# A change to a kernel

A Trainium2 kernel in raw Bass. Each change is traced through the code before it is run; then its result is given, and at the end why.

## The inputs

The reference program's inputs, by name, type and shape:

~~~text
L0_attn_x: float32 [32, 256, 128]
L0_attn_wq: float32 [128, 1024]
L0_attn_wk_down: float32 [128, 64]
L0_attn_wv_down: float32 [128, 64]
L0_attn_wk_up: float32 [32, 128]
L0_attn_wv_up: float32 [32, 128]
L0_attn_wo: float32 [1024, 128]
L0_ffn_switch_w: float32 [128, 8]
L0_ffn_switch_b: float32 [8]
L0_ffn_w1: float32 [8, 128, 512]
L0_ffn_b1: float32 [8, 512]
L0_ffn_w2: float32 [8, 512, 128]
L0_ffn_b2: float32 [8, 128]
L1_attn_w_qkv: float32 [384, 128]
L1_attn_w_out: float32 [128, 128]
L1_attn_b_out: float32 [128]
L1_ffn_w_gate: int32 [384, 128]
L1_ffn_w_up: int32 [384, 128]
L1_ffn_w_down: int32 [128, 384]
L2_attn_ln_gamma: float32 [128]
L2_attn_ln_beta: float32 [128]
L2_attn_W_in: float32 [128, 512]
L2_attn_b_in: float32 [512]
L2_attn_conv_w: float32 [256, 3]
L2_attn_conv_b: float32 [256]
L2_attn_W_delta: float32 [256, 256]
L2_attn_b_delta: float32 [256]
L2_attn_W_out: float32 [256, 128]
L2_attn_b_out: float32 [128]
L2_ffn_W1: float32 [8, 512, 128]
L2_ffn_b1: float32 [8, 512]
L2_ffn_W2: float32 [8, 128, 512]
L2_ffn_b2: float32 [8, 128]
L3_attn_w_in: float32 [256, 128]
L3_attn_b_in: float32 [256]
L3_attn_w_a: float32 [128, 1, 32]
L3_attn_b_a: float32 [128]
L3_attn_w_b: float32 [128, 1, 32]
L3_attn_b_b: float32 [128]
L3_attn_w_out: float32 [128, 256]
L3_attn_b_out: float32 [128]
L3_ffn_wqkv: float32 [2, 128, 1536]
L3_ffn_q_scale: float32 [2, 64]
L3_ffn_k_scale: float32 [2, 64]
L3_ffn_wo: float32 [2, 512, 128]
L3_ffn_ln_g: float32 [2, 128]
L3_ffn_ln_b: float32 [2, 128]
L3_ffn_w1: float32 [2, 128, 682]
L3_ffn_b1: float32 [2, 682]
L3_ffn_w2: float32 [2, 341, 128]
L3_ffn_b2: float32 [2, 128]
~~~

## The kernel

This version passes the check below. Parts that the changes do not touch are left out, as marked.

~~~python
import itertools
from contextlib import ExitStack
from dataclasses import dataclass
import numpy as np
import concourse.bass as bass
from concourse import mybir
F32 = mybir.dt.float32
I32 = mybir.dt.int32
U32 = mybir.dt.uint32
BF16 = mybir.dt.bfloat16
ALU = mybir.AluOpType
ACT = mybir.ActivationFunctionType
AX = mybir.AxisListType
P = 128
B, T = 32, 256
# ... lines 16 to 22 left out
HEADS, N_KV, LAT = 8, 2, 32
# ... lines 24 to 36 left out
        self.inc = (sem, by)
    def at(self, i, n=0):
        first = self.base + (n + 1) * self.by
        return (self.sem, i * (self.per * self.by) + first)
# ... lines 41 to 53 left out
COMPUTE = [
    "mean", "centered", "squared", "variance", "deviation", "logged", "scaled", "normed", "copied",
    "projected", "freed_act", "freed_dve", "scores", "masked", "rowmax", "exps", "turned", "turned_sb",
    "mixed", "rowsum", "widened", "attended", "table", "sumsq", "rnorm", "straight", "crossed", "rotated", "unit",
    "up", "act_a", "act_b", "gated", "down", "silu", "weighed", "added", "prep", "prep_sb",
    "m1", "m2", "m3", "m4", "v1", "v2", "v3", "v4", "v5", "v6", "v7", "v8", "v9", "a1", "a2", "a3",
    "a4", "g1", "g2", "g3", "g4", "g5", "t_add", "first",
    "spread", "spread_sb", "q_ps", "q_sb", "k_ps", "k_sb", "v_ps", "v_sb", "o_ps", "o_sb",
    "v_mixed", "rawmax", "qt_ps", "qt_sb", "kt_ps", "kt_sb", "ot_ps", "ot_sb",
# ... lines 63 to 99 left out
        ps = ctx.enter_context(nc.psum_tensor("banks", [P, 8, C], F32))
# ... lines 101 to 127 left out
    views, at = [], 0
# ... lines 129 to 136 left out
    S = STEPS
# ... lines 138 to 148 left out
    S = STEPS
# ... lines 150 to 182 left out
def layer_norm(nc, ps, m, src, dst, ahead=(), clear=()):
    S, W = STEPS, 4
# ... lines 185 to 241 left out
def norm_pair(nc, ps, m, src, dst, dst2, gb):
    S, R, W = STEPS, 2 * ROUNDS, 4
    with ExitStack() as mem:
# ... lines 245 to 250 left out
        def out_free(c):
            return S["normed" if c % 2 == 0 else "added"].at(0, c // 2)
        with Stage(1, mean=R, squared=R, variance=R, logged=R, deviation=R, centered=R, scaled=R, copied=R, normed=R // 2,
                   added=R // 2, m1=R, m2=R, m3=R, a1=R, a2=R, a3=R, g1=R), nc.Block() as block:
            @block.tensor
            def _(pe):
                for n in range(R + 5):
# ... lines 258 to 264 left out
                    if 0 <= n - 2 < R:
# ... lines 266 to 271 left out
                        mm.then_inc(*S["copied"].inc)
# ... lines 273 to 281 left out
            def _(dve):
                for n in range(R + 4):
# ... lines 284 to 307 left out
                    if n % 2 == 0 and 0 <= n - 3 < R:
                        c = n - 3
                        dve.wait_ge(*S["copied"].at(0, c))
                        dve.tensor_copy(dst[:, tokens(c)], ps[:, 3 + c % 2]).then_inc(*S["added"].inc)
            @block.scalar
            def _(act):
                act.preload_act_table_set("natural_log_exp_and_others")
                for n in range(R + 6):
# ... lines 316 to 320 left out
                    if 0 <= n - 1 < R:
                        c = n - 1
                        act.wait_ge(*S["centered"].at(0, c))
                        if c >= 3:
                            act.wait_ge(*S["copied"].at(0, c - 3))
# ... lines 326 to 336 left out
                    if n % 2 == 1 and 0 <= n - 3 < R:
                        c = n - 3
                        act.wait_ge(*S["copied"].at(0, c))
                        act.activation(dst[:, tokens(c)], ps[:, 3 + c % 2], ACT.Copy).then_inc(*S["normed"].inc)
# ... lines 341 to 358 left out
def shift_in(pool, dst, src, i, u, width, free, parts=2, first=None):
    S = STEPS
# ... lines 361 to 364 left out
        at = (i * (parts * width) + u * width if first is None else first) + b * T
        pool.tensor_copy(dst[0:64, b, :], src[0:64, bass.ds(at, T)])
        last = pool.tensor_copy(dst[64:128, b, 1:T], src[64:128, bass.ds(at, T - 1)])
    last.then_inc(*S["copied"].inc)
# ... lines 369 to 410 left out
    S, R = STEPS, ROUNDS * 2
# ... lines 412 to 414 left out
        both, sb, zeros = buf("ident_switch", P, P + EXPERTS), buf("switch_b", P, EXPERTS), buf("zero_rows", P, 8, P)
# ... lines 416 to 532 left out
def latent_attention(nc, ps, m, w, first_pair, pairs, move, weights):
    S = STEPS
    W = 3 * P
    with ExitStack() as mem:
# ... lines 537 to 544 left out
        def here(i, n, per):
            return there(i, n, per, pairs)
        def pe_scores(pe, i, j):
            u, c, s = j % 8 // 4, j % 4 // 2, j % 2
            pe.wait_ge(*S["exps"].at(i, j - 2))
            if j % 4 == 0:
                pe.wait_ge(*S["k_sb"].at(i, j // 4))
                pe.wait_ge(*S["q_sb"].at(i, j // 4))
# ... lines 553 to 562 left out
                    mm = pe.matmul(bank(ps, b0 + e, 3, P)[64 * h:64 * h + 64, ::2], one[rows, rows],
                                   hide[rows, h:h + 1].to_broadcast([64, 2, P]), start=False, stop=True)
            mm.then_inc(*S["scores"].inc)
        def pe_turn(pe, i, j):
            pe.wait_ge(*S["exps"].at(i, j))
            pe.wait_ge(*S["turned_sb"].at(i, j - 1))
            for e in range(2):
                for k in range(3):
                    mm = pe.transpose(ps[:, 4 + e, k * P:(k + 1) * P], pr[:, j % 2, e, k * P:(k + 1) * P], m["ident"][:])
            mm.then_inc(*S["turned"].inc)
        def pe_mix(pe, i, g):
            u, c = g % 4 // 2, g % 2
            pe.wait_ge(*S["turned_sb"].at(i, 2 * g + 1))
            pe.wait_ge(*S["v_sb"].at(i, g // 2))
            if c == 0:
                pe.wait_ge(*S["attended"].at(i, g // 2 - 1))
            for kb in range(2):
                for r in range(4):
                    mm = pe.matmul(ps[32 * r:32 * r + 32, 6, c * T + kb * P:(c + 1) * T], v[:, u, kb, c * LAT:(c + 1) * LAT],
                                   pt[:, (2 * g + r // 2) % 4, r % 2, kb * T:T + kb * P], start=(kb == 0), stop=(kb == 1))
            mm.then_inc(*S["mixed"].inc)
        def pe_spread(pe, i, n):
            pe.wait_ge(*S["widened"].at(i, n))
            if here(i, n + 2, 2):
                pe.wait_ge(*S["k_sb"].at(i, n + 2))
            for c in range(2):
                for qb in range(2):
                    mm = pe.transpose(ps[:, 7, (2 * c + qb) * P:(2 * c + qb + 1) * P],
                                      wide[:, qb, c * P:(c + 1) * P], m["ident"][:])
            mm.then_inc(*S["spread"].inc)
        def pe_project(pe, i, n, w, name):
            for c in range(2):
                mm = pe.matmul(ps[:, 7, c * T:(c + 1) * T], w(c), xf[:, n % 2], start=True, stop=True)
            mm.then_inc(*S[name].inc)
        def pe_out(pe, i, n):
            pe.wait_ge(*S["attended"].at(i, n))
            for c in range(2):
                mm = pe.matmul(ps[:, 7, 0:T], wv[:, c], ot[:, c], start=(c == 0), stop=(c == 1))
            mm.then_inc(*S["o_ps"].inc)
        def pe_v(pe, i, n):
            for tb in range(2):
                mm = pe.matmul(ps[:, 7, T + tb * 64:T + (tb + 1) * 64], xf[:, n % 2, tb * P:(tb + 1) * P], wvd[:],
                               start=True, stop=True)
            mm.then_inc(*S["v_ps"].inc)
        names = dict(copied=2, scores=8, rowmax=8, exps=8, turned=8, turned_sb=8, mixed=4, rowsum=2, widened=2, spread=2,
                     spread_sb=2, attended=2, q_ps=2, q_sb=2, k_ps=2, k_sb=2, v_ps=2, v_sb=2, o_ps=2, o_sb=2)
        with Stage(pairs, **names), Stage(1, moved0=TOK), nc.Block() as block:
            @block.tensor
            def _(pe):
# ... lines 612 to 623 stand in the diff
                            pe.wait_ge(*S["k_sb"].at(i, u + 1))
                            pe.wait_ge(*S["spread_sb"].at(i, u - 1))
                            pe_project(pe, i, u + 1, lambda c: wq[:, c], "q_ps")
                        if at == 2:
                            if here(i, u + 1, 2):
                                pe.wait_ge(*S["q_sb"].at(i, u + 1))
                            if here(i, u - 1, 2):
                                pe_out(pe, i, u - 1)
                            if here(i, u + 1, 2):
                                pe_v(pe, i, u + 1)
                        if at == 3 and here(i, u + 2, 2):
                            pe.wait_ge(*S["o_sb"].at(i, u - 1))
                            pe.wait_ge(*S["v_sb"].at(i, u + 1))
                            pe.wait_ge(*S["copied"].at(i, u + 2))
                            pe_project(pe, i, u + 2, lambda c: wk[:, c].rearrange("p r l -> p (r l)"), "k_ps")
                written_out(pairs, 1, 1, body)
            @block.gpsimd
            def _(pool):
                tiles = iter(range(TOK))
                for i in range(-1, pairs + 1):
                    for u in range(2):
                        if here(i, u - 1, 2):
                            pool.wait_ge(*S["rowsum"].at(i, u - 1))
                            pool.wait_ge(*S["spread"].at(i, u - 2))
                            pool.tensor_copy(wide[:].rearrange("p q (h l) -> p (q h) l", l=LAT),
                                             rs[:].rearrange("p q h -> p (q h)").unsqueeze(2)
                                             .to_broadcast([P, 2 * HEADS, LAT])).then_inc(*S["widened"].inc)
                        if here(i, u + 2, 2):
                            at = (i * 2 + 2 * first_pair + u + 2) * T
                            pool.wait_ge(*S["v_ps"].at(i, u))
                            pool.tensor_copy(xf[:, u], m["xn"][:, at:at + T]).then_inc(*S["copied"].inc)
                        if here(i, u, 2):
                            for t in itertools.islice(tiles, TOK // (2 * pairs) - 1):
                                move(pool, t)
                            if here(i, u + 1, 2):
                                pool.wait_ge(*S["q_sb"].at(i, u + 1))
                            move(pool, next(tiles))
                pool.wait_ge(*S["moved0"].at(0, TOK - 1))
            @block.sync
            def _(sp):
                for dst, src in weights:
                    sp.dma_start(dst, src).then_inc(S["loaded"].sem, 16)
                sp.wait_ge(S["loaded"].sem, S["loaded"].base + 16 * len(weights))
            @block.scalar
            def _(act):
                act.preload_act_table_set("exp_and_others")
                def exps(i, j):
                    u, c, s = j % 8 // 4, j % 4 // 2, j % 2
                    act.wait_ge(*S["rowmax"].at(i, j))
# ... lines 673 to 682 left out
                def body(i):
                    for t in range(8):
# ... lines 685 to 687 left out
                        if at == 0 and here(i, u - 1, 2):
                            act.wait_ge(*S["spread"].at(i, u - 1))
                            act.wait_ge(*S["attended"].at(i, u - 2))
                            act.activation(rt[:], ps[:, 7], ACT.Copy).then_inc(*S["spread_sb"].inc)
                        if at == 1 and here(i, u + 1, 2):
                            act.wait_ge(*S["q_ps"].at(i, u + 1))
                            act.wait_ge(*S["scores"].at(i, 4 * u - 1))
                            act.activation(qt[:, 1 - u], bank(ps, 7, 2, T), ACT.Copy).then_inc(*S["q_sb"].inc)
                        if at == 2:
                            if here(i, u - 1, 2):
                                act.wait_ge(*S["o_ps"].at(i, u - 1))
                            if here(i, u + 1, 2):
                                act.wait_ge(*S["v_ps"].at(i, u + 1))
                                act.wait_ge(*S["mixed"].at(i, 2 * u - 1))
                                act.activation(v[:, 1 - u], ps[:, 7, T:T + P].rearrange("p (t l) -> p t l", t=2),
                                               ACT.Copy).then_inc(*S["v_sb"].inc)
                            if here(i, u - 1, 2):
                                act.wait_ge(S["first"].sem, PRIME)
                                act.activation(m["s"][:, bass.ds((i * 2 + 2 * first_pair + u - 1) * T, T)], ps[:, 7, 0:T], ACT.Copy)\
# ... lines 707 to 709 left out
            def _(dve):
# ... lines 711 to 717 left out
                def body(i):
                    for t in range(8):
# ... lines 720 to 724 left out
                        if at == 2 and here(i, u - 1, 2):
# ... lines 726 to 728 left out
                            dve.tensor_tensor(ot[:], bank(ps, 6, 2, T), rt[:].rearrange("p (c t) -> p c t", c=2), ALU.mult)\
                                .then_inc(*S["attended"].inc)
# ... lines 731 to 736 left out
                        if at == 3 and here(i, u + 2, 2):
                            dve.wait_ge(*S["k_ps"].at(i, u + 2))
                            dve.wait_ge(*S["scores"].at(i, t))
                            dve.tensor_copy(kt[:, u], bank(ps, 7, 2, T)).then_inc(*S["k_sb"].inc)
# ... lines 741 to 745 left out
    S = STEPS
# ... lines 747 to 752 left out
        before, ones = buf("before", P, P), buf("ones", P, E * TOK)
# ... lines 754 to 847 left out
def expert_tiles(nc, ps, m, r, up_w, down_w, bias2, sorted_x, sorted_y):
    S = STEPS
    G, LAG = TILES // 4, 2
    with ExitStack() as mem:
# ... lines 852 to 854 left out
        with Stage(1, turned=G, copied=G, up=TILES, gated=TILES, act_a=TILES, down=TILES, added=TILES, g1=TILES, g2=TILES,
                   fetched0=G // 3, fetched1=G // 3, fetched2=G // 3, stored0=G // 2, stored1=G // 2), nc.Block() as block:
            @block.sync
            def _(sp):
# ... lines 859 to 862 left out
                for g in range(G):
                    sp.wait_ge(*S["added"].at(0, 4 * g + 3))
# ... lines 865 to 871 left out
            def _(pe):
                def turn(g):
                    pe.wait_ge(*S[f"fetched{g % 3}"].at(0, g // 3))
                    pe.wait_ge(*S["copied"].at(0, g - 1))
# ... lines 876 to 879 left out
                for n in range(TILES + LAG):
                    if n < TILES:
                        pe.wait_ge(*S["g1"].at(0, n))
                        if n % 4 == 0:
                            pe.wait_ge(*S["copied"].at(0, n // 4))
# ... lines 885 to 890 left out
                    if d >= 0:
                        pe.wait_ge(*S["act_a"].at(0, d))
                        pe.wait_ge(*S["g2"].at(0, d))
                        pe.wait_ge(*S["added"].at(0, d - 2))
# ... lines 895 to 901 left out
            def _(pool):
                for n in range(TILES):
                    e = pool.value_load(r["tile"][0:1, n:n + 1], min_val=0, max_val=EXPERTS - 1)
                    pool.wait_ge(*S["added"].at(0, n - 4))
# ... lines 906 to 909 left out
            def _(act):
                act.preload_act_table_set("gelu_apprx_tanh_and_others")
                def take_w1(n):
# ... lines 913 to 915 left out
                    act.activation(w1[:, n % 2], up_w[:, bass.ds(e, 1), :].rearrange("p a b -> p (a b)"), ACT.Copy)\
# ... lines 917 to 924 left out
            def _(dve):
                def keep_turned(g):
                    dve.wait_ge(*S["turned"].at(0, g))
                    dve.wait_ge(*S["up"].at(0, 4 * (g - 1) - 1))
                    dve.tensor_copy(xt[:, g % 2], ps[:, 0]).then_inc(*S["copied"].inc)
                keep_turned(0)
                for n in range(TILES + LAG):
# ... lines 932 to 938 left out
                    if d >= 0:
# ... lines 940 to 942 left out
                        dve.tensor_tensor(ys[:, d // 4 % 2, d % 4], ps[:, 4 + d % 2, 0:P], w2[:, d % 4, FF0:], ALU.add)\
                            .then_inc(*S["added"].inc)
                    if n % 4 == 1 and n // 4 + 1 < G:
                        keep_turned(n // 4 + 1)
def gate_tokens(nc, ps, m, r, got):
    S, R = STEPS, ROUNDS * 2
    with ExitStack() as mem:
        gate = on_chip(nc, mem)("gate", P, 2, C)
        with Stage(R, silu=1, turned=1, weighed=1, added=1), nc.Block() as block:
# ... lines 952 to 968 left out
            def _(dve):
                for c in range(R + 1):
                    if c < R:
                        dve.wait_ge(*S["turned"].at(c, 0))
                        dve.wait_ge(*S["added"].at(c, -2))
                        dve.tensor_tensor(gate[:, c % 2], ps[:, c % 4], m["s"][:, c * C:(c + 1) * C], ALU.mult)\
                            .then_inc(*S["weighed"].inc)
                    if c >= 1:
                        x = m["x"][:, (c - 1) * C:c * C]
                        dve.wait_ge(*S["weighed"].at(c, -1))
                        dve.tensor_tensor(x, x, gate[:, (c - 1) % 2], ALU.add).then_inc(*S["added"].inc)
# ... lines 980 to 982 left out
def linear_attention(nc, ps, m, weights, ahead):
    S, R = STEPS, 2 * ROUNDS
    KV_AT, Q_AT, HEADS_AT, DEN_AT, OUT_AT = 0, 2, 3, 5, 6
    with ExitStack() as mem:
# ... lines 987 to 1001 left out
        with Stage(1, kv_ps=R, q_ps=R, k_exp=R, k_relu=R, v_sb=R, q_exp=R, q_relu=R, k_phi=R, q_phi=R, heads_ps=R,
# ... lines 1003 to 1022 left out
            def _(pe):
                def sum_heads(c):
                    pe.wait_ge(*S["k_phi"].at(0, c))
                    pe.wait_ge(*S["v_sb"].at(0, c))
# ... lines 1027 to 1033 left out
                def project(c):
                    pe.wait_ge(*S["weighed"].at(0, c))
                    pe.wait_ge(*S["o_sb"].at(0, c - 1))
                    pe.matmul(ps[:, OUT_AT], wout[:], y[:, c % 2], start=True, stop=True).then_inc(*S["o_ps"].inc)
                def key_value(c):
                    pe.wait_ge(*S["k_relu"].at(0, c - 1))
                    pe.wait_ge(*S["v_sb"].at(0, c - 1))
# ... lines 1041 to 1044 left out
                def query(c):
                    pe.wait_ge(*S["q_relu"].at(0, c - 1))
                    pe.matmul(ps[:, Q_AT], wq[:, 0:P], m["xn"][:, tokens(c)], start=True, stop=True).then_inc(*S["q_ps"].inc)
# ... lines 1048 to 1072 left out
            def _(act):
                act.preload_act_table_set("exp_and_others")
                act.wait_ge(S["g5"].sem, S["g5"].base + 3)
                def heads(c):
                    act.wait_ge(*S["heads_ps"].at(0, c))
                    act.wait_ge(*S["k_heads"].at(0, c - 2))
                    act.activation(ksum[:, c % 2], ps[:, HEADS_AT, 0:2 * (P + 1)].rearrange("p (b d) -> p b d", b=2)[:, :, P],
                                   ACT.Copy).then_inc(*S["k_sum"].inc)
                    act.wait_ge(*S["k_sum"].at(0, c))
                    act.wait_ge(*S["den_ps"].at(0, c - 2))
                    for b in range(2):
                        last = act.activation(kd[:, c % 2, b], blocks[:], ACT.Copy, scale=ksum[:, c % 2, b:b + 1])
                    last.then_inc(*S["k_heads"].inc)
                def out(c):
                    act.wait_ge(*S["o_ps"].at(0, c))
                    act.activation(m["s"][:, tokens(c)], ps[:, OUT_AT], ACT.Identity, bias=bout[:, 0:1])\
                        .then_inc(*S["o_sb"].inc)
                def features(c):
# ... lines 1091 to 1097 left out
                    act.activation(va[:, c % 2, :, 0:P].rearrange(pair, n=2), both[:, :, :, 1], ACT.Copy)\
                        .then_inc(*S["v_sb"].inc)
                    act.wait_ge(*S["q_ps"].at(0, c))
                    act.wait_ge(*S["q_phi"].at(0, c - 2))
                    act.activation(qe[:, c % 2], ps[:, Q_AT], ACT.Exp).then_inc(*S["q_exp"].inc)
                    act.activation(qr[:, c % 2], ps[:, Q_AT], ACT.Relu).then_inc(*S["q_relu"].inc)
# ... lines 1104 to 1150 left out
def integer_ffn(nc, ps, m, raw, ahead):
    S, R = STEPS, 2 * ROUNDS
    FT = HID1 // P
    OUT_AT = 4
    with ExitStack() as mem:
# ... lines 1156 to 1163 left out
        with Stage(1, prep=2, gate_ps=FT * R, up=FT * R, act_a=FT * R, gated=FT * R, down=FT * R, silu=R, weighed=R,
                   added=R), nc.Block() as block:
# ... lines 1166 to 1169 left out
            def _(pe):
                pe.wait_ge(*S["prep"].at(0, 1))
                for e, c, f in steps():
                    if e >= 0:
# ... lines 1174 to 1176 left out
                        pe.matmul(ps[:, OUT_AT + c % 2], w[:, 2, f * P:(f + 1) * P], hd[:, e % 3], start=(f == 0),
# ... lines 1178 to 1189 left out
            def _(act):
                act.preload_act_table_set("silu_and_others")
                def branch(c):
                    act.wait_ge(*S["down"].at(0, FT * c + FT - 1))
                    act.wait_ge(*S["added"].at(0, c - 2))
                    act.activation(gate[:, c % 2], ps[:, OUT_AT + c % 2], ACT.Silu).then_inc(*S["silu"].inc)
# ... lines 1196 to 1204 left out
            def _(dve):
# ... lines 1206 to 1208 left out
                def add(c):
# ... lines 1210 to 1213 left out
                    dve.tensor_tensor(m["x"][:, tokens(c)], m["x"][:, tokens(c)], gate[:, c % 2], ALU.add)\
                        .then_inc(*S["added"].inc)
# ... lines 1216 to 1238 left out
def scan_mixer(nc, ps, m, weights):
    S, R = STEPS, 2 * ROUNDS
    IT = INNER // P
    E = T + 1
    with ExitStack() as mem:
# ... lines 1244 to 1257 left out
        with Stage(1, prep=3, prep_sb=1, value_ps=R, high_ps=R, padded=R, tapped=R, convolved=R, value=2 * R, gate_ps=2 * R, gate=2 * R, delta_ps=2 * R, tanh=2 * R, delta=2 * R,
                   b_scan=2 * R, swept=2 * R, both=2 * R, fused=2 * R, o_ps=R, added=R), nc.Block() as block:
            @block.tensor
            def _(pe):
# ... lines 1262 to 1287 left out
                def project(c):
                    pe.wait_ge(*S["fused"].at(0, IT * c + 1))
                    pe.wait_ge(*S["added"].at(0, c - 2))
# ... lines 1291 to 1353 left out
            def _(dve):
# ... lines 1355 to 1371 left out
                def out(c):
                    dve.wait_ge(*S["o_ps"].at(0, c))
                    dve.scalar_tensor_tensor(m["s"][:, tokens(c)], ps[:, 6 + c % 2], bout[:, 0:1], m["xn"][:, tokens(c)],
                                             ALU.add, ALU.add).then_inc(*S["added"].inc)
# ... lines 1376 to 1412 left out
def grouped_ffn(nc, ps, m, a):
    S = STEPS
    R = GROUPS // 2
    IT = INTER // P
    with ExitStack() as mem:
# ... lines 1418 to 1422 left out
        with Stage(R, fetched0=4, fetched1=4, m1=2, v1=2, m2=4, silu=4, weighed=4, added=4), nc.Block() as block:
# ... lines 1424 to 1457 left out
            def _(act):
                act.preload_act_table_set("silu_and_others")
                for i in range(R):
                    for k in range(4):
                        act.wait_ge(*S["m2"].at(i, k))
                        act.wait_ge(*S["added"].at(i, k - 2))
# ... lines 1464 to 1466 left out
            def _(dve):
                for i in range(R):
# ... lines 1469 to 1473 left out
                    for k in range(4):
# ... lines 1475 to 1479 left out
                        dve.tensor_tensor(x, x, gate[:, k % 2], ALU.add).then_inc(*S["added"].inc)
# ... lines 1481 to 1504 left out
def conv_mixer(nc, ps, m, weights, ahead):
    S = STEPS
# ... lines 1507 to 1511 left out
    with ExitStack() as mem:
# ... lines 1513 to 1523 left out
        with Stage(R, m1=ZS, a1=ZS, v1=ZS, m2=2 * SETS, v2=2 * SETS, a2=SETS, v3=SETS, v4=OUTS, m3=OUTS, a3=OUTS), \
# ... lines 1525 to 1556 left out
                    for z in range(ZS):
                        act.wait_ge(*S["m1"].at(i, z))
                        act.wait_ge(*S["v1"].at(i, z - 4))
                        act.activation(zb[:, z % 4], ps[:, z % 2, :], ACT.Identity, bias=bi[:, z % 2:z % 2 + 1])\
                            .then_inc(*S["a1"].inc)
                    for g in range(SETS):
                        act.wait_ge(*S["v2"].at(i, 2 * g + 1))
                        act.wait_ge(*S["v3"].at(i, g - 1))
                        act.activation(sg, cc[:, g % 2], ACT.Sigmoid).then_inc(*S["a2"].inc)
                    for k in range(OUTS):
                        act.wait_ge(*S["m3"].at(i, k))
                        act.wait_ge(S["first"].sem, PRIME)
                        act.activation(m["s"][:, bass.ds(i * (SEQS * T) + k * C, C)], ps[:, 6 + k % 2, :],
                                       ACT.Identity, bias=bo[:, 0:1]).then_inc(*S["a3"].inc)
            @block.vector
            def _(dve):
                def add_bias(i, n):
                    dve.wait_ge(*S["m2"].at(i, n))
                    dve.wait_ge(*S["v3"].at(i, n // 2 - 2))
                    dve.tensor_tensor(cc[:, n // 2 % 2, n % 2].rearrange("p (c n) -> p c n", c=CS),
                                      bank(ps, 2 + n % 4, CS, SEQS * K),
                                      bt[:, n % 2, n // 2 * CS:(n // 2 + 1) * CS].unsqueeze(2)
                                      .to_broadcast([P, CS, SEQS * K]), ALU.add).then_inc(*S["v2"].inc)
                def gate(i, g):
                    dve.wait_ge(*S["a2"].at(i, g))
                    for q in range(2):
                        last = dve.tensor_tensor(zt[:, q, g * CS:(g + 1) * CS],
                                                 cc[:, g % 2, q].rearrange("p (c b k) -> p c b k", c=CS, b=SEQS),
                                                 sg[:, 1 - q].rearrange("p (c b k) -> p c b k", c=CS, b=SEQS),
                                                 ALU.mult)
                    last.then_inc(*S["v3"].inc)
                for i in range(R):
                    for z in range(ZS):
                        dve.wait_ge(*S["a1"].at(i, z))
                        seqs = zt[:, z % 2, :, z // 2 * 2:z // 2 * 2 + 2]
                        dve.transpose(seqs.rearrange("p c b k -> p b k c"),
                                      zb[:, z % 4].rearrange("p (b k t) -> p b k t", b=2, k=K)[:, :, :, ::-1])\
                            .then_inc(*S["v1"].inc)
                    for n in range(2 * SETS):
                        add_bias(i, n)
                        if n % 2 and n > 1:
                            gate(i, n // 2 - 1)
                    gate(i, SETS - 1)
                    dve.wait_ge(*S["v3"].at(i, SETS - 1))
                    for k in range(OUTS):
                        dve.wait_ge(*S["m3"].at(i, k - 2))
                        for q in range(2):
                            seqs = zt[:, q, :, 2 * k:2 * k + 2]
                            last = dve.transpose(ob[:, k % 2, q].rearrange("p (b k t) -> p b k t", b=2, k=K),
# ... lines 1606 to 1613 stand in the diff
               (w[2], a["rope"]), (w[3][:, 0], a["L3_ffn_q_scale"][layer].partition_broadcast(P)),
               (w[3][:, 1], a["L3_ffn_k_scale"][layer].partition_broadcast(P))]
def local_attention(nc, ps, m, weights, ahead, ffn_weights, after, out):
    S = STEPS
    QW = HEADS * DH
    R = TOK // 4
    with ExitStack() as mem:
        buf = on_chip(nc, mem)
        wqkv, wo, rope, qks = weights
        tab = buf("rope_scaled", P, 2, 4, DH)
        hide, one = buf("hide", P, 2, 2, P, dt=BF16), buf("ident_bf", P, P, dt=BF16)
        hf, qk, sq = buf("hf", P, 2, 1, T), buf("qk_raw", P, 2, 2 * QW), buf("qk_sq", P, 2 * QW)
        st, tw = buf("qk_rot", P, 4, 2 * QW), buf("qk_cross", P, 2, 2 * QW)
        ss, rn = buf("sumsq", P, 16), buf("rnorm", P, 4, 16)
        qt, kt = buf("qt", P, 2, 4, P), buf("kt", P, 2, 4, T)
        va, vm = buf("v_tok", P, 4, QW), buf("v_mixed", P, QW)
        pr, pt = buf("probs", P, 2, HEADS, P), buf("probs_t", P, 2, C)
        nr, nm = buf("minus_raw", P, HEADS), buf("minus_max", P, 2, HEADS)
        sums, rs = buf("row_sums", P, 2, HEADS), buf("inv_sums", P, HEADS)
        o, ot = buf("attended_tok", P, QW), buf("ot", P, 4, P)
        first_in = (S["loaded"].sem, S["loaded"].base + 16 * len(ahead))
        ffn = gelu_ffn(nc, ps, m, mem, ffn_weights, first_in, R, out,
                       tw[:].rearrange("p k n -> p (k n)"), qk[:].rearrange("p k n -> p (k n)"), sq[:],
                       st[:].rearrange("p k n -> p (k n)"))
        pieces = {(R - 1, 3): (-9, -7), (R, 0): (-7, -4), (R, 1): (-4, -2), (R, 3): (-2, 6 * ROUNDS)}
        def slots(i, slot, eng, program):
            for k in range(4):
                slot(i, k)
                if isinstance(i, int) and (i, k) in pieces:
                    program(eng, *pieces[i, k])
        def here(i, n, per=4):
            return there(i, n, per, R)
        def by_head(x):
            return x.rearrange("p (h d) -> p h d", d=DH)
        def by_half(x):
            return x.rearrange("p (h a d) -> p h a d", a=2, d=DH // 2)
        def misc(k, j):
            return 6 + (len(MISC) * k + j) % 2
        def pe_free(pe, i, k, j):
            u = len(MISC) * k + j - 2
            while u >= -4 * len(MISC):
                k, j = divmod(u, len(MISC))
                name, ahead = MISC[j]
                if here(i, k + ahead):
                    pe.wait_ge(*S[name].at(i, k + ahead))
                    return
# ... lines 1660 to 1666 stand in the diff
                for w in range(2):
                    pe.matmul(bank(ps, b0 + par, 4, P)[64 * w:64 * w + 64], one[rows, rows],
                              hide[rows, tb, w:w + 1].to_broadcast([64, 4, P]), start=True, stop=False)
            keys = kt[:, k // 2].rearrange("p c (w t) -> p c w t", t=WINDOW)
            for c in range(4):
                for par in range(2):
                    rows = slice(64 * par, 64 * par + 64)
                    for w in range(2):
                        if tb == 0:
                            near = keys[rows, c, 0:2]
                        else:
                            near = keys[rows, c, 2:4] if w else keys[rows, c, 2:0:-1]
                        mm = pe.matmul(ps[64 * w:64 * w + 64, b0 + par, c * P:(c + 1) * P],
                                       qt[rows, k % 2, c, 64 * w:64 * w + 64], near, start=False, stop=(c == 3))
            mm.then_inc(*S["scores"].inc)
        def pe_turn(pe, i, k, h):
            pe.wait_ge(*S["exps"].at(i, 2 * k + h))
            if h:
                pe.wait_ge(*S["turned_sb"].at(i, 2 * k))
            for n in range(4):
                mm = pe.transpose(ps[:, 4, n * P:(n + 1) * P], pr[:, k % 2, 4 * h + n], m["ident"][:])
            mm.then_inc(*S["turned"].inc)
        def pe_mix(pe, i, k, h):
            tb = k % 2
# ... lines 1691 to 1696 stand in the diff
                    pe.wait_ge(*S["v_mixed"].at(i, k // 2))
            for n in range(4):
                at = slice((4 * h + n) * DH, (4 * h + n + 1) * DH)
                for w in range(2):
# ... lines 1701 to 1711 stand in the diff
            pe_free(pe, i, k, j)
            n = k + 1
            pe.wait_ge(*S["unit" if name == "kt" else "rotated"].at(i, n))
            for c in range(4):
                first = (name == "kt") * QW + c * P
                mm = pe.transpose(ps[:, misc(k, j), c * P:(c + 1) * P], st[:, n % 4, first:first + P], m["ident"][:])
            mm.then_inc(*S[name + "_ps"].inc)
        per = dict.fromkeys(["q_ps", "k_ps", "v_ps", "q_sb", "k_sb", "v_sb", "squared", "straight", "sumsq", "v1", "logged",
                             "rnorm", "crossed", "rotated", "unit", "qt_ps", "kt_ps", "qt_sb", "kt_sb", "scores",
                             "rawmax", "rowmax", "rowsum", "attended", "ot_ps", "ot_sb", "o_ps", "added"], 4)
        per.update(copied=2, v_mixed=2, exps=8, turned=8, turned_sb=8, mixed=8)
        with Stage(R, **per), Stage(1, **ffn.per), nc.Block() as block:
            @block.sync
            def _(sp):
                fetch(sp, ahead)
                sp.wait_ge(*S["o_ps"].at(R - 1, 3))
                for to, at in after:
                    sp.dma_start(to, at).then_inc(S["loaded"].sem, 16)
                sp.wait_ge(S["loaded"].sem, S["loaded"].base + 16 * (len(ahead) + len(after)))
                ffn.sp(sp)
            @block.gpsimd
            def _(pool):
                pool.memset(hf[:], 0.0).then_inc(S["g5"].sem, 1)
                pool.wait_ge(S["g5"].sem, S["g5"].base + 2)
                for tb in range(2):
                    for w in range(2):
                        pool.tensor_tensor(tab[:, tb, 2 * w], rope[:, tb, 2 * w], qks[:, w], ALU.mult)
                        last = pool.tensor_tensor(
                            tab[:, tb, 2 * w + 1].rearrange("p (a d) -> p a d", a=2),
                            rope[:, tb, 2 * w + 1].rearrange("p (a d) -> p a d", a=2),
                            qks[:, w].rearrange("p (a d) -> p a d", a=2)[:, ::-1], ALU.mult)
                last.then_inc(S["g5"].sem, 1)
                pool.wait_ge(S["g5"].sem, S["g5"].base + 3)
                def cross(i, k, w):
                    n = (k + 2) % 2
                    at = slice(w * QW, (w + 1) * QW)
                    return pool.tensor_tensor(
                        by_half(tw[:, n, at]), by_half(qk[:, n, at])[:, :, ::-1, :],
                        tab[:, n, 2 * w + 1].rearrange("p (a d) -> p a d", a=2).unsqueeze(1)
                        .to_broadcast([P, HEADS, 2, DH // 2]), ALU.mult)
                def slot(i, k):
                    if here(i, k + 1):
                        heads = by_head(st[:, (k + 1) % 4, QW:])
                        pool.wait_ge(*S["rnorm"].at(i, k + 1))
                        pool.wait_ge(*S["rotated"].at(i, k + 1))
                        pool.tensor_tensor(heads, heads, rn[:, (k + 1) % 4, 8:].unsqueeze(2).to_broadcast([P, HEADS, DH]),
                                           ALU.mult).then_inc(*S["unit"].inc)
                    if here(i, k + 2):
                        pool.wait_ge(*S["q_sb"].at(i, k + 2))
                        pool.wait_ge(*S["k_sb"].at(i, k + 2))
                        pool.wait_ge(*S["rotated"].at(i, k))
                        cross(i, k, 0)
                        if here(i, k):
                            pool.wait_ge(*S["rowmax"].at(i, k))
                        cross(i, k, 1).then_inc(*S["crossed"].inc)
                    if k % 2 and here(i, k):
                        pool.wait_ge(*S["v_sb"].at(i, k))
                        pool.wait_ge(*S["mixed"].at(i, 2 * (k - 2) + 1))
                        if here(i, k + 1):
                            pool.wait_ge(*S["unit"].at(i, k + 1))
                        if here(i, k + 2):
                            pool.wait_ge(*S["crossed"].at(i, k + 2))
                        pool.tensor_copy(vm[0:64], va[0:64, k % 4])
                        pool.tensor_copy(vm[64:128], va[64:128, k % 4 - 1]).then_inc(*S["v_mixed"].inc)
                        pool.wait_ge(*S["v_mixed"].at(i, k // 2))
                    if k % 2 == 0 and here(i, k + 4):
                        first = (i * 2 + k // 2 + 2) * T
                        pool.wait_ge(*S["unit"].at(i, k + 1))
                        pool.wait_ge(*S["crossed"].at(i, k + 2))
                        shift_in(pool, hf[:, k // 2], m["xn"], i, 0, T, S["v_ps"].at(i, k + 1), first=first)
                        pool.wait_ge(*S["copied"].at(i, k // 2 + 2))
                written_out(R, 1, 0, lambda i: [slot(i, k) for k in range(4)])
                ffn.pool(pool)
            @block.tensor
            def _(pe):
                def slot(i, k):
                    if here(i, k):
                        pe_scores(pe, i, k)
                    if here(i, k + 1):
                        pe_turn_qk(pe, i, k, QT_AT, "qt")
                    if here(i, k - 3):
                        pe_free(pe, i, k, OUT_AT)
                        for c in range(4):
# ... lines 1795 to 1801 stand in the diff
                        pe_turn_qk(pe, i, k, KT_AT, "kt")
                    if here(i, k + 3):
                        pe_project(pe, i, k, k + 3, K_AT, "k")
                    if here(i, k - 1):
                        pe_turn(pe, i, k - 1, 1)
                    if here(i, k + 1):
                        pe_project(pe, i, k, k + 1, V_AT, "v")
                    if here(i, k - 2):
                        pe_free(pe, i, k, OT_AT)
                        pe.wait_ge(*S["attended"].at(i, k - 2))
                        for c in range(4):
                            mm = pe.transpose(ps[:, misc(k, OT_AT), c * P:(c + 1) * P], o[:, c * P:(c + 1) * P],
                                              m["ident"][:])
                        mm.then_inc(*S["ot_ps"].inc)
                    if here(i, k - 1):
                        pe_mix(pe, i, k - 1, 0)
                        pe_mix(pe, i, k - 1, 1)
                written_out(R, 1, 1, lambda i: slots(i, slot, pe, ffn.pe))
            @block.scalar
            def _(act):
                act.preload_act_table_set("natural_log_exp_and_others")
                def exps(i, k, heads):
                    for head in heads:
                        c, par = divmod(head, 2)
                        last = act.activation(pr[:, k % 2, head], ps[:, 2 * (k % 2) + par, c * P:(c + 1) * P], ACT.Exp,
                                              scale=rn[:, k % 4, head:head + 1], bias=nm[:, k % 2, 4 * par + c:4 * par + c + 1],
                                              accum_out=sums[:, k % 2, head:head + 1])
                    return last
                def slot(i, k):
                    if here(i, k + 1):
                        act.wait_ge(*S["qt_ps"].at(i, k + 1))
                        act.wait_ge(*S["scores"].at(i, k - 1))
                        act.activation(qt[:, (k + 1) % 2], bank(ps, misc(k, QT_AT), 4, P), ACT.Copy)\
                            .then_inc(*S["qt_sb"].inc)
                    if here(i, k + 2):
                        act.wait_ge(*S["k_sb"].at(i, k + 2))
                        act.wait_ge(*S["sumsq"].at(i, k + 1))
                        act.activation(sq[:], qk[:, k % 2], ACT.Square).then_inc(*S["squared"].inc)
                    if here(i, k + 3):
                        act.wait_ge(*S["q_ps"].at(i, k + 3))
# ... lines 1842 to 1848 stand in the diff
                        act.wait_ge(*S["rowsum"].at(i, k - 2))
                        exps(i, k, range(0, 2))
                    if here(i, k + 1):
                        act.wait_ge(*S["kt_ps"].at(i, k + 1))
                        act.wait_ge(*S["scores"].at(i, k - 1))
                        act.activation(kt[:, (k + 1) // 2 % 2, :, (k + 1) % 2 * P:((k + 1) % 2 + 1) * P],
                                       bank(ps, misc(k, KT_AT), 4, P), ACT.Copy).then_inc(*S["kt_sb"].inc)
                    if here(i, k + 3):
                        act.wait_ge(*S["k_ps"].at(i, k + 3))
                        act.activation(qk[:, (k + 3) % 2, QW:], ps[:, misc(k, K_AT)], ACT.Copy).then_inc(*S["k_sb"].inc)
                    if here(i, k):
                        exps(i, k, range(2, 4)).then_inc(*S["exps"].inc)
                    if here(i, k + 2):
                        r = rn[:, (k + 2) % 4]
                        act.wait_ge(*S["v1"].at(i, k + 2))
                        act.wait_ge(*S["rowmax"].at(i, k - 2))
                        act.activation(r, ss[:], ACT.Ln).then_inc(*S["logged"].inc)
                        act.wait_ge(*S["logged"].at(i, k + 2))
                        act.activation(r, r, ACT.Exp, scale=-0.5).then_inc(*S["rnorm"].inc)
                    if here(i, k + 1):
                        act.wait_ge(*S["v_ps"].at(i, k + 1))
                        act.wait_ge(*S["mixed"].at(i, 2 * (k - 2) + 1))
                        act.activation(va[:, (k + 1) % 4], ps[:, misc(k, V_AT)], ACT.Copy).then_inc(*S["v_sb"].inc)
                    if here(i, k - 2):
                        act.wait_ge(*S["ot_ps"].at(i, k - 2))
                        act.wait_ge(*S["o_ps"].at(i, k - 3))
                        act.activation(ot[:], bank(ps, misc(k, OT_AT), 4, P), ACT.Copy).then_inc(*S["ot_sb"].inc)
                    if here(i, k):
                        act.wait_ge(*S["turned"].at(i, 2 * (k - 2) + 1))
                        exps(i, k, range(4, 8)).then_inc(*S["exps"].inc)
                written_out(R, 1, 1, lambda i: slots(i, slot, act, ffn.act))
            @block.vector
            def _(dve):
                dve.tensor_scalar(qks[:, 0], qks[:, 0], 8.0, None, ALU.mult)
                band = m["band"]
                low, high = slice(0, 64), slice(64, P)
                own = [band[low, 0, 0:64], band[high, 0, 64:P]]
                prev = [band[low, 1, 64:P], band[high, 0, 0:64]]
                none = [band[low, 0, 64:P], band[high, 1, 0:64]]
                for h, rows in enumerate((low, high)):
                    for (tb, w), (first, second) in {(0, 0): (own, none), (0, 1): (prev, own), (1, 0): (own, prev),
                                                     (1, 1): (prev, own)}.items():
                        dve.tensor_scalar(hide[rows, tb, w, 0:64], first[h], -1e30, None, ALU.max)
                        dve.tensor_scalar(hide[rows, tb, w, 64:], second[h], -1e30, None, ALU.max)
                dve.tensor_copy(one[:], m["ident"][:]).then_inc(S["g5"].sem, 1)
                dve.wait_ge(S["g5"].sem, S["g5"].base + 3)
                def turned(i, k, h):
                    dve.wait_ge(*S["turned"].at(i, 2 * k + h))
                    dve.wait_ge(*S["mixed"].at(i, 2 * (k - 1) + h))
                    dve.tensor_copy(pt[:, h], ps[:, 4]).then_inc(*S["turned_sb"].inc)
                def slot(i, k):
                    if here(i, k - 2):
# ... lines 1901 to 1905 left out
                        dve.tensor_tensor(by_head(o[:]), bank(ps, 5, HEADS, DH),
                                          rs[:].unsqueeze(2).to_broadcast([P, HEADS, DH]), ALU.mult)\
                            .then_inc(*S["attended"].inc)
# ... lines 1909 to 1920 left out
                    if here(i, k - 3):
# ... lines 1922 to 1924 left out
                        dve.tensor_tensor(xn, xn, ps[:, misc(k, OUT_AT), 0:P], ALU.add).then_inc(*S["added"].inc)
# ... lines 1926 to 1935 left out
                    if here(i, k + 2):
                        n = (k + 2) % 4
                        dve.wait_ge(*S["k_sb"].at(i, k + 2))
                        dve.wait_ge(*S["q_sb"].at(i, k + 2))
                        dve.wait_ge(*S["kt_ps"].at(i, k - 2))
                        for w in range(2):
                            at = slice(w * QW, (w + 1) * QW)
                            last = dve.tensor_tensor(by_head(st[:, n, at]), by_head(qk[:, n % 2, at]),
# ... lines 1944 to 1970 left out
def gelu_ffn(nc, ps, m, mem, weights, ready, LR, out, hs_home, h_home, rows_home, wide_home):
    S, R = STEPS, 2 * ROUNDS
    FT = 3
    OUT_AT, ROWS_AT, BACK_AT = 7, 0, 1
# ... lines 1975 to 1996 left out
    def pool_program(pool):
# ... lines 1998 to 2000 left out
        for n in range(R + 1):
            if n < R:
# ... lines 2003 to 2005 left out
                pool.wait_ge(*S["added"].at(n, 3))
# ... lines 2007 to 2012 left out
    def pe_program(pe, lo, hi):
        for e, c, f in steps(lo, hi):
# ... lines 2015 to 2020 left out
            if e == -2:
                pe.wait_ge(*S["turned_sb"].at(LR - 1, 7))
                pe.wait_ge(*S["attended"].at(LR - 1, 3))
                pe.wait_ge(*S["ot_sb"].at(LR - 1, 3))
                pe.wait_ge(*S["added"].at(LR - 1, 3))
# ... lines 2026 to 2039 left out
            if e >= 0:
# ... lines 2041 to 2043 left out
                pe.matmul(ps[:, OUT_AT], w2[:, f], hd[:, e % 3], start=(f == 0), stop=(f == FT - 1))\
# ... lines 2045 to 2090 left out
    def dve_program(dve, lo, hi):
# ... lines 2092 to 2101 left out
        def add(c):
# ... lines 2103 to 2105 left out
            dve.scalar_tensor_tensor(xn, ps[:, OUT_AT], b2[:, 0:1], xn, ALU.add, ALU.add).then_inc(*S["t_add"].inc)
# ... lines 2107 to 2187 left out
~~~

## The check

Each version is built for the chip and then run in the instruction-level simulator with its race detector on. The run must end, and the outputs must be finite and agree with the reference within bounds. A version can fail by a data race, a semaphore race, a deadlock, NaN or inf, wrong values, a read of memory that it has not written, or a refusal by the build. The simulator fills memory that was never written with NaN and refuses most reads of bytes that still belong to an earlier tile. The race detector takes semaphore waits and drains, with what follows from them, as order. Queue order serves between TensorE's matmuls and transposes, except in the row-tile case below; on another engine it does not order a compute instruction's write after an earlier compute instruction's read, whatever the distance. It also counts as data races, when nothing orders them, two engines on one PSUM bank and 32-partition quadrant, reads included; two matmuls from different row tiles of one tiling mode into one bank and quadrant; and two Pool instructions in which different Q7 cores both read or both write the same 16 partitions, the cores being counted from each operand's start partition. A wait on an engine's compute instruction covers its earlier compute instructions. Most reads of SBUF or PSUM bytes last written under another tensor's name are refused, padding included.

## Change 1, to the kernel above

~~~diff
--- before.py
+++ after.py
@@ -612,12 +612,12 @@
                 def body(i):
                     for t in range(8):
                         u, at = t // 4, t % 4
+                        if t % 2 == 0 and here(i, t // 2 - 2, 4):
+                            pe_mix(pe, i, t // 2 - 2)
                         if here(i, t + 1, 8):
                             pe_scores(pe, i, t + 1)
                         if here(i, t - 1, 8):
                             pe_turn(pe, i, t - 1)
-                        if t % 2 and here(i, (t - 3) // 2, 4):
-                            pe_mix(pe, i, (t - 3) // 2)
                         if at == 0 and here(i, u - 1, 2):
                             pe_spread(pe, i, u - 1)
                         if at == 1 and here(i, u + 1, 2):
@@ -1606,8 +1606,8 @@
                                                  seqs.rearrange("p c b k -> p b k c"))
                         last.then_inc(*S["v4"].inc)
         S["loaded"].base += 16 * len(ahead)
-MISC = [("qt_sb", 1), ("added", -3), ("q_sb", 3), ("kt_sb", 1), ("k_sb", 3), ("v_sb", 1), ("ot_sb", -2)]
-QT_AT, OUT_AT, Q_AT, KT_AT, K_AT, V_AT, OT_AT = range(7)
+MISC = [("qt_sb", 1), ("added", -3), ("kt_sb", 1), ("k_sb", 3), ("v_sb", 1), ("ot_sb", -2)]
+QT_AT, OUT_AT, KT_AT, K_AT, V_AT, OT_AT = range(6)
 def local_weights(area, a, layer):
     w = carve(area, (QKV,), (4, P), (2, 4, DH), (2, DH))
     return w, [(w[0], a["L3_ffn_wqkv"][layer]), (w[1], a["L3_ffn_wo"][layer].rearrange("(c p) o -> p c o", p=P)),
@@ -1660,7 +1660,7 @@
                 u -= 2
         def pe_scores(pe, i, k):
             tb, b0 = k % 2, 2 * (k % 2)
-            if not here(i, k + 2):
+            if not here(i, k):
                 pe.wait_ge(*S["qt_sb"].at(i, k))
             for par in range(2):
                 rows = slice(64 * par, 64 * par + 64)
@@ -1691,6 +1691,8 @@
             if h:
                 pe.wait_ge(*S["turned_sb"].at(i, 2 * k + 1))
             else:
+                if here(i, k + 4):
+                    pe.wait_ge(*S["q_sb"].at(i, k + 4))
                 if not here(i, k + 1):
                     pe.wait_ge(*S["v_sb"].at(i, k))
                 if tb:
@@ -1701,11 +1703,15 @@
                     mm = pe.matmul(ps[64 * w:64 * w + 64, 5, at], pt[:, h, n * P + 64 * w:n * P + 64 * w + 64],
                                    vm[:, at] if tb and not w else va[:, k % 4, at], start=True, stop=True)
             mm.then_inc(*S["mixed"].inc)
+        def pe_project_q(pe, i, k):
+            n = k + 3
+            pe.wait_ge(*S["attended"].at(i, k - 2))
+            pe.wait_ge(*S["copied"].at(i, n // 2))
+            pe.matmul(ps[:, 5], hf[:, n // 2 % 2, 0, n % 2 * P:(n % 2 + 1) * P], wqkv[:, 0:QW], start=True, stop=True)\
+                .then_inc(*S["q_ps"].inc)
         def pe_project(pe, i, k, n, j, name):
             pe_free(pe, i, k, j)
             w = "qkv".index(name) * QW
-            if name == "q":
-                pe.wait_ge(*S["copied"].at(i, n // 2))
             pe.matmul(ps[:, misc(k, j)], hf[:, n // 2 % 2, 0, n % 2 * P:(n % 2 + 1) * P], wqkv[:, w:w + QW],
                       start=True, stop=True).then_inc(*S[name + "_ps"].inc)
         def pe_turn_qk(pe, i, k, j, name):
@@ -1795,7 +1801,7 @@
                             mm = pe.matmul(ps[:, misc(k, OUT_AT), 0:P], wo[:, c], ot[:, c], start=(c == 0), stop=(c == 3))
                         mm.then_inc(*S["o_ps"].inc)
                     if here(i, k + 3):
-                        pe_project(pe, i, k, k + 3, Q_AT, "q")
+                        pe_project_q(pe, i, k)
                     if here(i, k - 1):
                         pe_turn(pe, i, k - 1, 0)
                     if here(i, k + 1):
@@ -1842,7 +1848,7 @@
                         act.wait_ge(*S["squared"].at(i, k + 1))
                         act.wait_ge(*S["straight"].at(i, k + 1))
                         act.wait_ge(*S["crossed"].at(i, k + 1))
-                        act.activation(qk[:, (k + 3) % 2, 0:QW], ps[:, misc(k, Q_AT)], ACT.Copy).then_inc(*S["q_sb"].inc)
+                        act.activation(qk[:, (k + 3) % 2, 0:QW], ps[:, 5], ACT.Copy).then_inc(*S["q_sb"].inc)
                     if here(i, k):
                         act.wait_ge(*S["rowmax"].at(i, k))
                         act.wait_ge(*S["turned"].at(i, 2 * (k - 2)))
~~~

### Trace

1. The hunks in order.
 - Hunk 1, `latent_attention` PE body: `pe_mix` moves from the end part of odd `t` (g=(t-3)//2) to the head of even `t` (g=t//2-2). It touches bank 6, `pt`, `v`, `mixed`.
 - Hunk 2, `MISC`: loses its `q_sb` entry and has 6 entries. Bank choice `misc` and the walk in `pe_free` change for banks 6 and 7.
 - Hunk 3, local `pe_scores`: the guard of the `qt_sb` wait becomes `not here(i, k)`.
 - Hunk 4, local `pe_mix`: gains a wait on `q_sb` at k+4 when h is 0.
 - Hunk 5: new `pe_project_q` writes bank 5 after waits on `attended` k-2 and `copied`. `pe_project` loses its q branch.
 - Hunk 6: the slot calls `pe_project_q(pe, i, k)`.
 - Hunk 7: ACT reads `ps[:, 5]` for `q_sb`.

2. Hunk 1, coverage. Over t=0,2,4,6 the relative g is -2,-1,0,1. With i from the prologue to `pairs`, every g is issued once, the last (4·pairs-1) at i=pairs, t=2. Negative g give the same slots: g=-2 has u=1, c=0, and `(2 * g + r // 2) % 4` is 0 or 1.

3. Hunk 1, could it lock or free a buffer late? mix(g) is now issued at t=2g+4, before that slot's scores. `pe_out` at t=4u+2 needs attended(u-1), which needs mix(2u-1), issued at the head of the same slot. `v_sb` waits `mixed` 2u-1, issued at that head too, before `pe_v`. `pt` slot j%4 is rewritten after turn(j), at PE t=j+1; for j even its old reader is mix(j/2-2), issued at t=j, still ahead of turn(j). The c==0 mix of g=2u is at t=4u+4, after attended(u-1). The q and k projections now passed ahead of mix wait on `k_sb`, `spread_sb`, `o_sb`, `v_sb`, none of which needs the mix that moved past them. The DVE lines 720 to 728 are left out, so its exact waits are not seen; nothing printed breaks.

4. Hunk 2. With six entries the banks are qt 6, out 7, kt 6, k 7, v 6, ot 7. The PE issues them in that order in each slot. In the steady state `pe_free` finds: qt after v_sb(k), out after ot_sb(k-3), kt after qt_sb(k+1), k after added(k-3), v after kt_sb(k+1), ot after k_sb(k+3). Each is the reader of the previous write to that bank. The readers use the same `misc(k, j)`. Nothing collides in banks 6 and 7.

5. Hunk 3. `pe_scores` is called only under `here(i, k)`, so its qt_sb wait is dead. Who now orders ACT's write of `qt` before the scores? In slot k-1 the kt transpose runs when `here(i, k)`; its `pe_free` has u=6(k-1)+0, name `qt_sb`, ahead 1, giving a wait on qt_sb(k). The PE queue thus holds before scores(k). `kt_sb` k is met by the V projection of slot k-1 in the same way. That closes it.

6. Hunks 4 to 7 in a middle trip, slot k. Bank 5 was written by mix(k-2) in slot k-1 and read by DVE attended(k-2). `pe.wait_ge(*S["attended"].at(i, k - 2))` orders the q projection of k+3 after that read. ACT waits `q_ps` and copies bank 5. At the end of the slot mix(k-1) waits `q_sb` at (k-1)+4 = k+3. The cycle is closed in order. Is there a deadlock? attended(k-2) is first in DVE slot k, and ACT's q_sb(k+3) waits on squared, straight and crossed of k+1, all slot k-1 work. No printed wait leads back to mix(k-1).

7. Hunk 5 in the first trips. What orders one q projection after ACT has read the previous one, while no mix runs? mix(0) first runs in slot 1, but q(0) is issued in slot -3 (i=-1, k=1, since `here(i, k + 3)` is global 0). By hand:
 - i=-1, k=1: q(0) waits attended at global -5, already met, and `copied` at (-1, 4//2=2), the first copy. It writes bank 5. K(0): `pe_free` starts at u=7 and every entry down the list is not `here`, so there is no wait.
 - i=-1, k=2: scores, qt, out are not `here` (qt would be global -1). q(1): attended at global -4, met; `copied` at (-1, 5//2=2), the same value as before, met. The matmul writes bank 5 over all 128 partitions.
 - ACT in the same span: `wait_ge(q_ps(0))`, then `act.activation(qk[...], ps[:, 5], ACT.Copy)`.

8. Does another PE wait fall between q(0) and q(1)? K(1) does wait on k_sb(0) (u=1+6-... : from u=13 (added, not here), u=11 (ot_sb, not here), u=9, which is (1,3), k_sb at 4, global 0). ACT issues k_sb(0) after q_sb(0), so this wait would cover the read, but K(1) stands after q(1) in the slot. The index base in step 7 agrees: 6·2+3-2=13. Nothing earlier waits on ACT.

9. The old form had `pe_free(pe, i, k, j)` ahead of q as well, which walked back to the last live reader of its bank. That wait went with the hunk, and `attended` replaces it only once mixes run. The Trainium skill's PSUM page says a TensorE write and a ScalarE read on one bank and quadrant together raise a collision and the reader gets wrong data. Here the two are unordered, so the detector has its pair.

10. Later prologue trips: q(2) in slot -1 follows a qt transpose waiting rotated(0) and K(1)'s wait on k_sb(0), neither plainly covering q_sb(1). q(3) follows V(0) in slot -1, which waits kt_sb(0), after q_sb(2) on ACT; covered. q(4) is covered likewise by V(1).

11. Operands are legal: the q output is 512 fp32 columns, one bank, and ACT may read PSUM.

12. Forecast: the reordered latent mix and the dropped qt wait hold. The failure expected first is in the start of `local_attention`, where the matmul of q(1) can overwrite bank 5 while ACT's copy of q(0) reads it, with no semaphore between; a data race.

Verdict before the run: it fails with a data race (chance of passing: 4 in 100).

### Result

The version failed with a data race.

~~~text
PsumBankConflict: PSUM bank conflict (core 0): Activation READ(banks) and the earlier PE WRITE(banks) both use PSUM bank 5, partitions 0-31, and nothing orders them: the earlier instruction is PE instruction #4749 and engine Activation is only synchronized with PE instructions through #4747.
Prior Instruction I-20074 :  PE Matmult wait:S[copied]>=131 out=[dt.float32@banks_set+2560:[[4096, 128], [1, 512]]] in=[dt.float32@weights_set:[[2688, 128], [1, 512]], dt.float32@hf_21_set+128:[[512, 128], [1, 128]]] start_tensor_calc=True stop_tensor_calc=True tile_size=(128, 128) tile_position=(0, 0)  update:S[q_ps]++1
Current Instruction I-25709 : ACT Activation wait:S[crossed]>=63 out=[dt.float32@qk_raw_21_set:[[2048, 128], [1, 512]]] in=[dt.float32@banks_set+2560:[[4096, 128], [1, 512]], 0, 1, 0] func=ActivationFunctionType.Copy  update:S[q_sb]++1
~~~

## Trying a fix

Step 7 found this fault: PE #4749, with `hf_21_set+128`, is q(1) writing bank 5 (`+2560`); the Activation copying into `qk_raw_21_set` is q_sb(0), ordered only through #4747. A repair can make `pe_project_q` wait for `q_sb` k+2, which also settles step 10's q(2).

~~~diff
--- before.py
+++ after.py
@@ -1707,4 +1707,5 @@
             n = k + 3
             pe.wait_ge(*S["attended"].at(i, k - 2))
+            pe.wait_ge(*S["q_sb"].at(i, n - 1))
             pe.wait_ge(*S["copied"].at(i, n // 2))
             pe.matmul(ps[:, 5], hf[:, n // 2 % 2, 0, n % 2 * P:(n % 2 + 1) * P], wqkv[:, 0:QW], start=True, stop=True)\
~~~

Each q matmul now follows ACT's copy of the previous q, in the prologue too. For q(0) the count equals the stage's base, already met. No cycle is expected: q_sb(k+2) belongs to ACT's slot k-1 and needs squared, straight and crossed of k, none of which needs q(k+3). In middle trips mix(k-2) has already waited for it. The remaining risk is a second fault around banks 6 and 7 or in left-out lines of `gelu_ffn`, whose early pieces overlap the last slots. Chance of passing: 88 in 100.

The patched version passed the check.

The run confirms that waiting for the previous tile's `q_sb` removes the reported race while the change stays whole; it was not run on a chip. The patch cures the fault. Its wait is unguarded: from q(5) on, `pe_mix` has already waited for the same count, so there it repeats an order and gives up no overlap. The moved `pe_mix`, the shorter `MISC` and the `pe_scores` guard passed together, and no run tested one alone.

## Why change 1 failed

The deciding rule, in the check and the message, is that two engines on one PSUM bank and quadrant must be ordered. In the kernel before the change q(0) at k=1 sat in bank 7 and q(1) at k=2 in bank 6, and K(0)'s `pe_free` waited on q_sb(0). The Trainium skill's PSUM page calls such a collision an error with wrong read data, so a run on the chip could end with that error and wrong values.

The trace in hindsight. Steps 7 and 8 decided it, and the pair they named is the one that the message fits.

Step 9 is false for this pair: "That wait went with the hunk". Recounted with seven `MISC` entries, q(1) at k=2 starts at u=14 and goes 12, 10, 8 and on down without one live entry, so it had no such wait. What protected it was the other bank, and K(0), at u=9, waiting on q_sb(0).

Step 10's doubt about q(2) is not settled by the runs: the failing run reported only the earlier pair, and the patched version gives q(2) its own wait. The patched version's wait names q_sb(1) there and covers it.

Step 3 rested partly on left-out DVE lines. The patched version keeps the moved `pe_mix` and passed, which settles that for the simulator.

To carry over. When a change moves pipelined matmul outputs from alternating PSUM banks to one fixed bank, check in the prologue trips that each write is ordered after the previous reader, by its own wait or by an earlier one, because a wait on a later stage's semaphore is met at once there.
